# A change to a kernel

A Trainium2 kernel in Tile. Each change is traced through the code before it is run; then its result is given, and at the end why.

## The inputs

From the reference program:

~~~python
kernel_name = 'mk_seq_preln_d2_jaxref_r8_fac3f7'
~~~

The reference program's inputs, by name, type and shape:

~~~text
L0_attn_x: float32 [4, 1024, 128]
L0_attn_wq: float32 [128, 128]
L0_attn_bq: float32 [128]
L0_attn_wk: float32 [128, 128]
L0_attn_bk: float32 [128]
L0_attn_wv: float32 [128, 128]
L0_attn_bv: float32 [128]
L0_attn_wo: float32 [128, 128]
L0_attn_bo: float32 [128]
L0_attn_gamma: float32 [128]
L0_attn_beta: float32 [128]
L0_ffn_w1_w: float32 [512, 128]
L0_ffn_w1_s: float32 [512]
L0_ffn_w2_w: float32 [512, 128]
L0_ffn_w2_s: float32 [512]
L0_ffn_h1_w: float32 [512, 512]
L0_ffn_h1_s: float32 [512]
L0_ffn_h2_w: float32 [512, 512]
L0_ffn_h2_s: float32 [512]
L0_ffn_w3_w: float32 [128, 512]
L0_ffn_w3_s: float32 [128]
L1_attn_Wq: float32 [128, 128]
L1_attn_Wk: float32 [128, 128]
L1_attn_Wv: float32 [128, 128]
L1_attn_Wg: float32 [128, 128]
L1_attn_Wgk1: float32 [128, 16]
L1_attn_Wgk2: float32 [16, 128]
L1_attn_bgk2: float32 [128]
L1_attn_g_norm_w: float32 [16]
L1_attn_Wo: float32 [128, 128]
L1_ffn_W1: float32 [128, 32]
L1_ffn_b1: float32 [32]
L1_ffn_W2: float32 [32, 8]
L1_ffn_b2: float32 [8]
L1_ffn_Wa: float32 [8, 128, 512]
L1_ffn_Wb: float32 [8, 512, 128]
~~~

## The kernel

This version passes the check below. Parts that the changes do not touch are left out, as marked.

~~~python
import math
from collections import deque
from contextlib import ExitStack
import concourse.bass as bass
import concourse.tile as tile
from concourse import mybir
from concourse.masks import make_identity
F32 = mybir.dt.float32
F32R = mybir.dt.float32r
I32 = mybir.dt.int32
AF = mybir.ActivationFunctionType
ALU = mybir.AluOpType
AX = mybir.AxisListType
PSUM = bass.MemoryType.PSUM
P = 128
B, S, E = 4, 1024, 128
NT = B * S // P
TPB = S // P
EPS = 1e-5
class Block:
    def __init__(self, ctx: ExitStack, tc: tile.TileContext, ins, out):
        self.tc, self.nc, self.ins, self.out = tc, tc.nc, ins, out
        nc = self.nc
        self.const = ctx.enter_context(tc.tile_pool(name="const", bufs=1))
        self.xs = self.ctile([P, NT, E], "xs")
        self.ident = self.ctile([P, P], "ident")
        make_identity(nc, self.ident)
        self.mhalf = self.ctile([P, 16], "mhalf")
        nc.gpsimd.memset(self.mhalf, -0.5)
    def ctile(self, shape, name, dtype=F32):
        return self.const.tile(shape, dtype, name=name, tag=name)
    def load_x(self, x):
        src = x.rearrange("b s e -> (b s) e").rearrange("(n p) e -> p n e", p=P)
        h = TPB // 2
        for n in range(0, NT, h):
            self.nc.sync.dma_start(self.xs[:, n : n + h, :], src[:, n : n + h, :])
    def row_bcast(self, src, name):
        t = self.ctile([P, src.shape[0]], name)
        self.nc.sync.dma_start(t, src.partition_broadcast(P))
        return t
    def load(self, src, name):
        t = self.ctile(list(src.shape), name)
        self.nc.sync.dma_start(t, src)
        return t
    def load_later_weights(self):
        nc, ins = self.nc, self.ins
        self.ffn0_w, self.ffn0_s = {}, {}
        for name in ("w1", "w2", "h1", "h2", "w3"):
            w = ins[f"L0_ffn_{name}_w"]
            self.ffn0_w[name] = t = self.ctile([P, w.shape[0] // P, w.shape[1]], f"{name}_nat")
            nc.sync.dma_start(t, w.rearrange("(c p) i -> p c i", p=P))
            with nc.allow_non_contiguous_dma(reason="at most 512 words"):
                self.ffn0_s[name] = self.load(
                    ins[f"L0_ffn_{name}_s"].rearrange("(c p) -> p c", p=P), f"{name}_s"
                )
        self.gla_w = {
            name: self.load(ins[f"L1_attn_{name}"], f"g{name}")
            for name in ("Wq", "Wk", "Wv", "Wg", "Wgk1", "Wgk2")
        }
        heads = 8
        wo = ins["L1_attn_Wo"].rearrange("(h j) e -> j h e", h=heads)
        self.gla_w["Wo"] = t = self.ctile([P, E], "gWo")
        for j in range(wo.shape[0]):
            nc.sync.dma_start(t[j * heads : (j + 1) * heads, :], wo[j])
        self.gla_w["bgk2"] = self.load(ins["L1_attn_bgk2"].unsqueeze(1), "gbgk2")
        self.gla_w["g_norm_w"] = self.row_bcast(ins["L1_attn_g_norm_w"], "gg_norm_w")
        self.moe_w = {
            "W1": self.load(ins["L1_ffn_W1"], "mW1"),
            "b1": self.load(ins["L1_ffn_b1"].unsqueeze(1), "mb1"),
            "W2": self.load(ins["L1_ffn_W2"], "mW2"),
            "b2": self.row_bcast(ins["L1_ffn_b2"], "mb2"),
        }
    def norm_stats(self, pool, src, n):
        nc = self.nc
        st = pool.tile([P, n, 6], F32, name="ln_st", tag=f"ln_st{n}")
        mv = pool.tile([P, n, 2], F32, name="ln_mv", tag=f"ln_mv{n}")
        rs = pool.tile([P, n], F32, name="ln_rs", tag=f"ln_rs{n}")
        for i in range(n):
            nc.vector.bn_stats(st[:, i, :], src[:, i, :])
        for i in range(n):
            nc.vector.bn_aggr(mv[:, i, :], st[:, i, :])
        nc.vector.tensor_scalar(rs, mv[:, :, 1], EPS, None, ALU.add)
        nc.gpsimd.tensor_tensor(rs, rs, self.mhalf[:, :n], ALU.pow)
        return mv, rs
    def norm_apply(self, dst, src, mv, rs, i):
        self.nc.vector.tensor_scalar(
            dst, src, mv[:, i, 0:1], rs[:, i : i + 1], ALU.subtract, ALU.mult
        )
    def attention(self):
        tc, nc, ins, xs, ident = self.tc, self.nc, self.ins, self.xs, self.ident
        NC, D, T = 16, 8, 64
        NSET = 2
        NT2 = 4
        KH = 512
        scale = 1.0 / math.sqrt(D)
        with ExitStack() as ctx:
            cp = ctx.enter_context(tc.tile_pool(name="a_const", bufs=1))
            batchp = ctx.enter_context(tc.tile_pool(name="a_batch", bufs=2))
            work = ctx.enter_context(tc.tile_pool(name="a_work", bufs=2))
            expp = ctx.enter_context(tc.tile_pool(name="a_exp", bufs=5))
            ps_big = ctx.enter_context(tc.tile_pool(name="a_psb", bufs=3, space=PSUM))
            ps_acc = ctx.enter_context(tc.tile_pool(name="a_psa", bufs=1, space=PSUM))
            ps_misc = ctx.enter_context(tc.tile_pool(name="a_psm", bufs=1, space=PSUM))
            def ct(shape, name, dtype=F32):
                return cp.tile(shape, dtype, name=name, tag=name)
            wpad = {}
            for key in ("wq", "wk"):
                nat = ct([P, NC, D], f"{key}_nat")
                nc.sync.dma_start(nat, ins[f"L0_attn_{key}"].rearrange("i (c d) -> i c d", d=D))
                wp = ct([P, NC, 4, D], f"{key}_pad")
                nc.vector.tensor_copy(wp, nat.unsqueeze(2).to_broadcast([P, NC, 4, D]))
                wpad[key] = wp.rearrange("p c r d -> p c (r d)")
# ... lines 113 to 152 left out
            def misc():
                return ps_misc.tile([P, 512], F32, name="misc", tag="misc")
            def prepare(hf):
                bt = {}
                for key in ("q", "k"):
                    bt[key] = batchp.tile([P, NSET, NC, T], F32R, name=f"{key}{hf}", tag=key)
                bt["v"] = vaug[hf % 2]
                bt["xnb"] = batchp.tile([P, NT2, E], F32, name=f"xnb{hf}", tag="xnb")
                xn = batchp.tile([P, NT2, E], F32, name=f"xn{hf}", tag="xn", bufs=1)
                xnT = batchp.tile([P, NT2 * P], F32, name=f"xnT{hf}", tag="xnT", bufs=1)
                x_h = xs[:, hf * NT2 : (hf + 1) * NT2, :]
                got = {}
                def stats():
                    got["ln"] = self.norm_stats(work, x_h, NT2)
                def apply():
                    for n in range(NT2):
                        self.norm_apply(xn[:, n, :], x_h[:, n, :], *got["ln"], n)
                    nc.gpsimd.tensor_tensor(
                        bt["xnb"], xn, bo_b.unsqueeze(1).to_broadcast([P, NT2, E]), ALU.add
                    )
                def turn():
                    ps = misc()
                    for n in range(NT2):
                        nc.tensor.transpose(ps[:, n * P : (n + 1) * P], xn[:, n, :], ident)
                    nc.scalar.copy(xnT, ps)
                def project(key, c0):
# ... lines 179 to 190 left out
                    raw = work.tile([P, 4, NSET, T], F32, name="raw", tag="raw")
# ... lines 192 to 198 left out
                    hi = work.tile([P, 4, NSET, T], F32R, name="hi", tag="hi")
# ... lines 200 to 230 left out
            def maxima(s, bt, i):
                mTs[s] = mT = work.tile([P, NC * T], F32R, name="mT", tag="mT")
                qf = bt["q"][:, i].rearrange("p c t -> p (c t)")
                kf = bt["k"][:, i].rearrange("p c t -> p (c t)")
                nm = work.tile([P, 2, 8, 4], F32, name="nm", tag="nm")
                def step(n, jp):
                    ch, kh = n // 2, n % 2
                    ps = ps_big.tile([P, 2, KH], F32, name="mx", tag="big")
# ... lines 239 to 250 left out
                def place(h):
                    mp = mxpad[h]
                    def turn():
                        ps = misc()
                        for c in range(4):
                            nc.tensor.transpose(ps[:, c * P : (c + 1) * P], mp[:, c, :], ident)
                        nc.scalar.copy(mT[:, h * KH : (h + 1) * KH], ps)
                    sl = slice(4 * h, 4 * h + 4)
                    least = work.tile([P, 4, 4], F32, name="least", tag="least")
                    nc.vector.tensor_tensor(least, nm[:, 0, sl, :], nm[:, 1, sl, :], ALU.min)
                    hi = work.tile([P, 4, 4], F32R, name="mhi", tag="mhi")
# ... lines 262 to 274 left out
            def finish(hf, i, qh, oacc, ctok, xnb):
                got = {}
                def evacuate():
                    got["o"] = work.tile([P, KH], F32, name="o", tag="o", bufs=1)
                    nc.scalar.copy(got["o"], oacc)
                def normalize():
# ... lines 281 to 286 left out
                    rc = work.tile([P, 4, 4], F32, name="rc", tag="rc")
# ... lines 288 to 298 left out
                def project():
                    ps = misc()
                    for h in range(2):
                        nc.tensor.transpose(ps[:, h * P : (h + 1) * P], ctok[:, h, :], ident)
                    ctxT = work.tile([P, 2 * P], F32, name="ctxT", tag="ctxT")
                    nc.scalar.copy(ctxT, ps[:, : 2 * P])
                    got["cT"] = ctxT
                def output():
# ... lines 307 to 315 left out
                    y = work.tile([P, 2, E], F32, name="y", tag="y")
# ... lines 317 to 324 left out
                def residual():
                    y = got["y"]
                    z = work.tile([P, 2, E], F32, name="z", tag="z")
                    for h in range(2):
                        self.norm_apply(z[:, h, :], y[:, h, :], *got["ln"], h)
                    n0 = hf * NT2 + 2 * i
                    xt = xs[:, n0 : n0 + 2, :]
                    def row(t):
                        return t.unsqueeze(1).to_broadcast([P, 2, E])
                    nc.gpsimd.tensor_tensor(z, z, row(gamma_b), ALU.mult)
                    nc.gpsimd.tensor_tensor(z, z, row(beta_b), ALU.add)
                    nc.gpsimd.tensor_tensor(xt, xt, z, ALU.add)
# ... lines 337 to 340 left out
            def weighted(pend):
                for j in range(4):
                    nc.tensor.matmul(
                        pend["oacc"][32 * j : 32 * j + 32, :],
                        pend["v"][:, j, pend["ch"], :],
                        pend["p"][j // 2][:, j % 2, :],
                        start=pend["ch"] == 0,
                        stop=pend["ch"] == 7,
                    )
                if pend["ch"] == 7:
                    pend["finish"]()
# ... lines 352 to 357 left out
            LEAD = 10
            def all_maxima():
                for s, (hf, i) in enumerate(sets):
                    while i == 0 and ahead:
                        ahead.popleft()[1]()
                    yield from maxima(s, halves[hf], i)
# ... lines 364 to 374 left out
            def others():
                for queue in (after, ahead):
                    if queue:
                        banks, f = queue.popleft()
                        f()
                        if banks:
                            return
            pend = None
            for s, (hf, i) in enumerate(sets):
# ... lines 384 to 389 left out
                ctok = work.tile([P, 2, E], F32, name="ctok", tag="ctok")
                for qh in range(2):
                    oacc = ps_acc.tile([P, KH], F32, name="oacc", tag="oacc")
                    for ch in range(8):
                        mT = mTs[s]
                        pt = []
                        for jp in range(2):
                            ps = ps_big.tile([P, 2, KH], F32, name="sc", tag="big")
                            for jj in range(2):
                                rows = slice(32 * (2 * jp + jj), 32 * (2 * jp + jj) + 32)
                                nc.tensor.matmul(
# ... lines 401 to 403 left out
                                    start=True,
                                    stop=False,
                                )
                            for jj in range(2):
                                rows = slice(32 * (2 * jp + jj), 32 * (2 * jp + jj) + 32)
                                nc.tensor.matmul(
                                    ps[:, jj, :],
                                    ones[rows, :],
                                    mT[rows, qh * KH : (qh + 1) * KH],
                                    start=False,
                                    stop=True,
                                )
                            pr = expp.tile([P, 2, KH], F32, name="pr", tag="pr")
                            nc.scalar.activation(pr, ps, AF.Exp, scale=scale)
                            pt.append(pr)
                            next(follow, None)
                            if jp:
                                if pend:
                                    weighted(pend)
                            else:
                                others()
                        pend = dict(
                            oacc=oacc, v=cur["v"][:, 4 * i : 4 * i + 4], ch=ch, p=pt,
                            finish=(lambda a=(hf, i, qh, oacc, ctok, cur["xnb"]): finish(*a))
                            if ch == 7 else None,
                        )
            manual.__exit__(None, None, None)
            weighted(pend)
            while after:
                after.popleft()[1]()
    def turned_norm(self, pool, ps_pool, src, tag, n, keep=None):
        nc = self.nc
        mv, rs = self.norm_stats(pool, src, n)
        xn = keep
        if xn is None:
            xn = pool.tile([P, n, E], F32, name=f"{tag}n", tag=f"{tag}n")
        out = pool.tile([P, n * P], F32, name=f"{tag}T", tag=f"{tag}T")
        for h in range(0, n, 4):
            ps = ps_pool.tile([P, 512], F32, name=f"{tag}ps", tag="turn")
            for k in range(4):
                self.norm_apply(xn[:, h + k, :], src[:, h + k, :], mv, rs, h + k)
                nc.tensor.transpose(ps[:, k * P : (k + 1) * P], xn[:, h + k, :], self.ident)
            nc.vector.tensor_copy(out[:, h * P : (h + 4) * P], ps)
        return out
    def ffn0(self):
        tc, nc, xs, ident = self.tc, self.nc, self.xs, self.ident
        FC, TB = 4, 512
        w_nat = self.ffn0_w
        with ExitStack() as ctx:
            cp = ctx.enter_context(tc.tile_pool(name="f_const", bufs=1))
            work = ctx.enter_context(tc.tile_pool(name="f_work", bufs=2))
            ps_t = ctx.enter_context(tc.tile_pool(name="f_pst", bufs=2, space=PSUM))
            ps_m = ctx.enter_context(tc.tile_pool(name="f_psm", bufs=6, space=PSUM))
            wT = {}
            for name in ("w1", "w2", "h1", "h2", "w3"):
                nat = w_nat[name]
                oc_n, ic_n = nat.shape[1], nat.shape[2] // P
                t = cp.tile([P, ic_n, oc_n * P], F32, name=f"{name}T", tag=f"{name}T")
                for ic in range(ic_n):
                    ps = ps_t.tile([P, 512], F32, name="wps", tag="turn")
                    for oc in range(oc_n):
                        nc.tensor.transpose(
                            ps[:, oc * P : (oc + 1) * P], nat[:, oc, ic * P : (ic + 1) * P], ident
                        )
                    nc.any.tensor_copy(t[:, ic, :], ps[:, : oc_n * P])
                wT[name] = t
            sc = self.ffn0_s
            def linear(name, src, oc):
                ps = ps_m.tile([P, TB], F32, name="mm", tag="mm")
                n = wT[name].shape[1]
                for ic in range(n):
                    nc.tensor.matmul(
                        ps,
                        wT[name][:, ic, oc * P : (oc + 1) * P],
                        src[:, ic, :],
                        start=ic == 0,
                        stop=ic == n - 1,
                    )
                return ps
            def col(name, oc):
                return sc[name][:, oc : oc + 1]
            n_blocks = B * S // TB
            turned = self.turned_norm(work, ps_t, xs[:, 0:4, :], "f", 4)
            for blk in range(n_blocks):
                xT = turned.unsqueeze(1)
                h = work.tile([P, FC, TB], F32, name="h", tag="h")
                for oc in range(FC):
                    gate = linear("w1", xT, oc)
                    val = linear("w2", xT, oc)
                    sg = work.tile([P, TB], F32, name="sg", tag="sg")
                    nc.scalar.activation(sg, gate, AF.Silu, scale=col("w1", oc))
                    nc.vector.scalar_tensor_tensor(
                        h[:, oc, :], val, col("w2", oc), sg, ALU.mult, ALU.mult
                    )
                if blk + 1 < n_blocks:
                    n1 = 4 * (blk + 1)
                    turned = self.turned_norm(work, ps_t, xs[:, n1 : n1 + 4, :], "f", 4)
                for name in ("h1", "h2"):
                    g = work.tile([P, FC, TB], F32, name=f"g_{name}", tag=f"g_{name}")
                    for oc in range(FC):
                        ps = linear(name, h, oc)
                        nc.scalar.activation(g[:, oc, :], ps, AF.Gelu, scale=col(name, oc))
                    h = g
                ps = linear("w3", h, 0)
                yT = work.tile([P, TB], F32, name="yT", tag="yT")
                nc.vector.tensor_scalar(yT, ps, col("w3", 0), None, ALU.mult)
                self.add_turned(ps_t, yT, 4 * blk)
    def add_turned(self, ps_pool, yT, n0):
        nc = self.nc
        ps = ps_pool.tile([P, 512], F32, name="yps", tag="turn")
        for k in range(4):
            nc.tensor.transpose(ps[:, k * P : (k + 1) * P], yT[:, k * P : (k + 1) * P], self.ident)
        xt = self.xs[:, n0 : n0 + 4, :]
        nc.vector.tensor_tensor(xt, ps.rearrange("p (k e) -> p k e", k=4), xt, ALU.add)
    def gla(self):
        tc, nc, xs, ident = self.tc, self.nc, self.xs, self.ident
        H, HK, HV, GLR, HB = 8, 16, 16, 16, 512
        NH = S // HB
        with ExitStack() as ctx:
            cp = ctx.enter_context(tc.tile_pool(name="g_const", bufs=1))
            batchp = ctx.enter_context(tc.tile_pool(name="g_batch", bufs=2))
            work = ctx.enter_context(tc.tile_pool(name="g_work", bufs=2))
            ps_t = ctx.enter_context(tc.tile_pool(name="g_pst", bufs=2, space=PSUM))
            ps_v = ctx.enter_context(tc.tile_pool(name="g_psv", bufs=4, space=PSUM))
            ps_o = ctx.enter_context(tc.tile_pool(name="g_pso", bufs=1, space=PSUM))
            def ct(shape, name):
                return cp.tile(shape, F32, name=name, tag=name)
            nat = self.gla_w
            wgk1, wgk2, wo = nat["Wgk1"], nat["Wgk2"], nat["Wo"]
            bgk, gn_row = nat["bgk2"], nat["g_norm_w"]
            eps = ct([P, 1], "geps")
            nc.vector.memset(eps, EPS)
            wg = ct([P, HV, H], "gWg_p")
            nc.vector.tensor_copy(wg, nat["Wg"].rearrange("i (h j) -> i j h", h=H))
            wv_rep = ct([P, HV, H, HK], "gWv_rep")
            nc.vector.tensor_copy(
                wv_rep,
                nat["Wv"].rearrange("i (h j) -> i j h", h=H).unsqueeze(3)
                .to_broadcast([P, HV, H, HK]),
            )
            sel = ct([P, 4, 4, H], "gsel")
            nc.vector.memset(sel, 0.0)
            for a in range(4):
                nc.vector.tensor_reduce(
                    sel[:, a, a, :], ident.rearrange("p (h k) -> p h k", k=HK), AX.X, ALU.add
                )
            hmask = ct([P, H], "ghmask")
            nc.vector.tensor_reduce(
                hmask, ident.rearrange("p (j h) -> p h j", h=H), AX.X, ALU.add
            )
            mean = ct([P, HV, H], "gmean")
# ... lines 555 to 562 left out
            def bank(name):
                return ps_t.tile([P, HB], F32, name=name, tag="turn")
            def prepare(b):
                n0 = b * TPB
                xT = self.turned_norm(batchp, ps_t, xs[:, n0 : n0 + TPB, :], "g", TPB)
                qT = batchp.tile([P, S], F32, name="qT", tag="qT")
                kT = batchp.tile([P, S], F32, name="kT", tag="kT")
                dec = batchp.tile([P, S], F32, name="dec", tag="dec")
                low = work.tile([P, S], F32, name="low", tag="low", bufs=1)
                nc.scalar.preload_act_table_set("natural_log_exp_and_others")
                for hb in range(NH):
                    cols = slice(hb * HB, (hb + 1) * HB)
                    ps = bank("qps")
                    nc.tensor.matmul(ps, nat["Wq"], xT[:, cols], start=True, stop=True)
                    nc.scalar.mul(qT[:, cols], ps, HK ** -0.5)
                    ps = bank("kps")
                    nc.tensor.matmul(ps, nat["Wk"], xT[:, cols], start=True, stop=True)
                    nc.scalar.copy(kT[:, cols], ps)
                    ps = bank("lps")
                    nc.tensor.matmul(ps[:GLR], wgk1, xT[:, cols], start=True, stop=True)
                    lr = work.tile([GLR, HB], F32, name="lr", tag="lr")
                    nc.vector.tensor_copy(lr, ps[:GLR])
                    ps = bank("zps")
                    nc.tensor.matmul(ps, wgk2, lr, start=True, stop=True)
                    nc.vector.tensor_scalar(low[:, cols], ps, bgk, 0.0, ALU.add, ALU.min)
                    nc.scalar.activation(dec[:, cols], ps, AF.Abs, bias=bgk)
                nc.scalar.activation(dec, dec, AF.Exp, scale=-1.0)
                nc.scalar.activation(dec, dec, AF.Ln, bias=1.0)
                nc.gpsimd.tensor_tensor(low, low, dec, ALU.subtract)
                nc.scalar.activation(dec, low, AF.Exp, scale=1.0 / 16.0)
                return xT, qT, kT, dec
            cur = prepare(0)
            for b in range(B):
                xT, qT, kT, dec = cur
                acc = [ps_o.tile([P, HB], F32, name=f"acc{hb}", tag=f"acc{hb}") for hb in range(NH)]
                def gather(a, qhs):
                    for hb in range(NH):
                        for jq in range(4):
                            nc.tensor.matmul(
                                acc[hb][32 * jq : 32 * jq + 32, :],
                                sel[:, a].rearrange("p a h -> p (a h)"),
                                qhs[jq][:, hb * HB : (hb + 1) * HB],
                                start=a == 0,
                                stop=a == 3,
                            )
                pend = None
                for a in range(4):
                    qhs = []
                    for jq in range(4):
                        j = 4 * jq + a
                        kv = work.tile([P, S], F32, name="kv", tag="kv")
                        for hb in range(NH):
                            cols = slice(hb * HB, (hb + 1) * HB)
                            vr = ps_v.tile([P, HB], F32, name="vr", tag="vr")
# ... lines 617 to 624 left out
                        hs = work.tile([P, S], F32, name="hs", tag="hs")
                        nc.vector.tensor_tensor_scan(hs, dec, kv, 0.0, ALU.mult, ALU.add)
                        qh = work.tile([P, S], F32, name="qh", tag="qh", bufs=8)
# ... lines 628 to 632 left out
                if b + 1 < B:
                    cur = prepare(b + 1)
                gather(*pend)
                gated = work.tile([P, S], F32, name="gated", tag="gated")
                rms = work.tile([P, S], F32, name="rms", tag="rms", bufs=1)
                for hb in range(NH):
                    cols = slice(hb * HB, (hb + 1) * HB)
                    nc.scalar.activation(rms[:, cols], acc[hb], AF.Square)
                    ps = bank("ms")
                    nc.tensor.matmul(
                        ps, mean.rearrange("p j h -> p (j h)"), rms[:, cols], start=True, stop=True
                    )
                    nc.scalar.activation(rms[:, cols], ps, AF.Ln, bias=eps)
                nc.scalar.activation(rms, rms, AF.Exp, scale=-0.5)
                for hb in range(NH):
                    cols = slice(hb * HB, (hb + 1) * HB)
                    nc.vector.scalar_tensor_tensor(
                        gated[:, cols], acc[hb], gn, rms[:, cols], ALU.mult, ALU.mult
                    )
                    ps = bank("gps")
                    nc.tensor.matmul(
                        ps, wg.rearrange("p j h -> p (j h)"), xT[:, cols], start=True, stop=True
                    )
                    sg = work.tile([P, HB], F32, name="sg", tag="sg")
                    nc.scalar.activation(sg, ps, AF.Silu)
                    nc.gpsimd.tensor_tensor(gated[:, cols], gated[:, cols], sg, ALU.mult)
                    ps = bank("ops")
                    for k in range(4):
                        lo = hb * HB + k * P
                        nc.tensor.matmul(
                            ps[:, k * E : (k + 1) * E],
                            gated[:, lo : lo + P],
                            wo,
                            start=True,
                            stop=True,
                        )
                    n0 = b * TPB + 4 * hb
                    xt = xs[:, n0 : n0 + 4, :]
                    nc.vector.tensor_tensor(xt, ps.rearrange("p (k e) -> p k e", k=4), xt, ALU.add)
    def moe(self):
        tc, nc, ins, xs = self.tc, self.nc, self.ins, self.xs
        Z, K, RH, FF, FC, TB = 8, 3, 32, 512, 4, 512
        with ExitStack() as ctx:
            cp = ctx.enter_context(tc.tile_pool(name="m_const", bufs=1))
            batchp = ctx.enter_context(tc.tile_pool(name="m_batch", bufs=2))
            work = ctx.enter_context(tc.tile_pool(name="m_work", bufs=2))
            ps_t = ctx.enter_context(tc.tile_pool(name="m_pst", bufs=2, space=PSUM))
            ps_h = ctx.enter_context(tc.tile_pool(name="m_psh", bufs=4, space=PSUM))
            ps_z = ctx.enter_context(tc.tile_pool(name="m_psz", bufs=2, space=PSUM))
            def ct(shape, name, dtype=F32):
                return cp.tile(shape, dtype, name=name, tag=name)
            w1, b1, w2, b2 = (self.moe_w[k] for k in ("W1", "b1", "W2", "b2"))
            before = ct([P, Z, Z], "mbefore")
            nc.vector.memset(before, 0.0)
            zone = ct([P, Z], "mzone")
            rank_no = ct([P, K, Z], "mrank_no")
            for e in range(Z):
                if e:
                    nc.vector.memset(before[:, e, :e], 1.0)
                nc.vector.memset(zone[:, e : e + 1], float(e * P))
            for k in range(K):
                nc.vector.memset(rank_no[:, k, :], float(k))
            row_i = ct([P, 1], "mrow_i", I32)
            nc.gpsimd.iota(row_i, [[0, 1]], base=0, channel_multiplier=1)
            row_f = ct([P, 1], "mrow_f")
            nc.vector.tensor_copy(row_f, row_i)
            wa_rows = ins["L1_ffn_Wa"].rearrange("e d f -> (e d) f")
            wb_rows = ins["L1_ffn_Wb"].rearrange("e (p c) d -> (e p) (c d)", c=FC)
            def route(b, xT):
                pooled = work.tile([P, 1], F32, name="pooled", tag="pooled")
                nc.vector.tensor_reduce(pooled, xT, AX.X, ALU.add)
                ps = ps_t.tile([P, 512], F32, name="r1", tag="turn")
                nc.tensor.matmul(ps[:RH, 0:1], w1, pooled, start=True, stop=True)
                hid = work.tile([RH, 1], F32, name="hid", tag="hid")
                nc.scalar.activation(hid, ps[:RH, 0:1], AF.Tanh, bias=b1, scale=1.0 / S)
                hid_all = work.tile([RH, P], F32, name="hid_all", tag="hid_all")
                nc.vector.tensor_copy(hid_all, hid.to_broadcast([RH, P]))
                ps = ps_t.tile([P, 512], F32, name="r2", tag="turn")
                nc.tensor.matmul(ps[:, :Z], hid_all, w2, start=True, stop=True)
                lg = work.tile([P, Z], F32, name="lg", tag="lg")
                nc.vector.tensor_tensor(lg, ps[:, :Z], b2, ALU.add)
                nmax = work.tile([P, 1], F32, name="nmax", tag="nmax")
                nc.vector.tensor_reduce(nmax, lg, AX.X, ALU.max, negate=True)
                pr = work.tile([P, Z], F32, name="pr", tag="pr")
                nc.scalar.activation(pr, lg, AF.Exp, bias=nmax)
                tot = work.tile([P, 1], F32, name="tot", tag="tot")
# ... lines 719 to 723 left out
                gt = work.tile([P, Z, Z], F32, name="gt", tag="gt")
                eq = work.tile([P, Z, Z], F32, name="eq", tag="eq")
# ... lines 726 to 729 left out
                rank = work.tile([P, Z], F32, name="rank", tag="rank")
                nc.vector.tensor_reduce(rank, gt, AX.X, ALU.add)
                hot = work.tile([P, K, Z], F32, name="hot", tag="hot")
# ... lines 733 to 735 left out
                pick = work.tile([P, K, Z], F32, name="pick", tag="pick")
# ... lines 737 to 739 left out
                wt = work.tile([P, K], F32, name="wt", tag="wt")
# ... lines 741 to 747 left out
                at = work.tile([P, K], F32, name="at", tag="at")
                nc.vector.tensor_reduce(at, hot, AX.X, ALU.add)
                nc.vector.tensor_scalar(at, at, row_f, None, ALU.add)
                at_i = work.tile([P, K], I32, name="at_i", tag="at_i")
                nc.vector.tensor_copy(at_i, at)
                zones = []
                for k in range(K):
                    wa = batchp.tile([P, FF], F32, name=f"wa{k}", tag=f"wa{k}")
                    wb = batchp.tile([P, FC * E], F32, name=f"wb{k}", tag=f"wb{k}")
# ... lines 757 to 766 left out
            def prepare(b):
                x_b = xs[:, b * TPB : (b + 1) * TPB, :]
                xn = batchp.tile([P, TPB, E], F32, name="xn", tag="xn")
                xT = self.turned_norm(batchp, ps_t, x_b, "m", TPB, keep=xn)
                zones = route(b, xT)
                nc.gpsimd.tensor_tensor(x_b, x_b, xn, ALU.add)
                return xT, zones
            dst = self.out.rearrange("b s e -> (b s) e").rearrange("(n p) e -> p n e", p=P)
            cur = prepare(0)
            for b in range(B):
                xT, zones = cur
                for hb in range(S // TB):
                    zT = ps_z.tile([P, TB], F32, name="zT", tag="zT")
                    steps = [(k, fc) for k in range(K) for fc in range(FC)]
                    pend = []
                    def down():
                        n, g = pend.pop(0)
                        k, fc = steps[n]
                        nc.tensor.matmul(
                            zT,
                            zones[k][1][:, fc * E : (fc + 1) * E],
                            g,
                            start=n == 0,
                            stop=n == len(steps) - 1,
                        )
                    for n, (k, fc) in enumerate(steps):
                        ps = ps_h.tile([P, TB], F32, name="up", tag="up")
                        nc.tensor.matmul(
                            ps,
                            zones[k][0][:, fc, :],
                            xT[:, hb * TB : (hb + 1) * TB],
                            start=True,
                            stop=True,
                        )
                        g = work.tile([P, TB], F32, name="g", tag="g", bufs=4)
                        nc.scalar.activation(g, ps, AF.Gelu_apprx_tanh)
                        pend.append((n, g))
                        if len(pend) > 2:
                            down()
                    if hb == 0 and b + 1 < B:
                        cur = prepare(b + 1)
                    while pend:
                        down()
                    zS = work.tile([P, TB], F32, name="zS", tag="zS")
                    nc.vector.tensor_copy(zS, zT)
                    n0 = b * TPB + 4 * hb
                    self.add_turned(ps_t, zS, n0)
                    nc.sync.dma_start(dst[:, n0 : n0 + 4, :], xs[:, n0 : n0 + 4, :])
def tile_block(tc, ins, out):
    with ExitStack() as ctx:
        k = Block(ctx, tc, ins, out)
        k.load_x(ins["L0_attn_x"])
        k.attention()
        k.ffn0()
        k.gla()
        k.moe()
_INS = [
    "L0_attn_x", "L0_attn_wq", "L0_attn_bq", "L0_attn_wk", "L0_attn_bk", "L0_attn_wv",
    "L0_attn_bv", "L0_attn_wo", "L0_attn_bo", "L0_attn_gamma", "L0_attn_beta",
    "L0_ffn_w1_w", "L0_ffn_w1_s", "L0_ffn_w2_w", "L0_ffn_w2_s", "L0_ffn_h1_w", "L0_ffn_h1_s",
    "L0_ffn_h2_w", "L0_ffn_h2_s", "L0_ffn_w3_w", "L0_ffn_w3_s",
    "L1_attn_Wq", "L1_attn_Wk", "L1_attn_Wv", "L1_attn_Wg", "L1_attn_Wgk1", "L1_attn_Wgk2",
    "L1_attn_bgk2", "L1_attn_g_norm_w", "L1_attn_Wo",
    "L1_ffn_W1", "L1_ffn_b1", "L1_ffn_W2", "L1_ffn_b2", "L1_ffn_Wa", "L1_ffn_Wb",
]
def kernel(**inputs):
    import numpy as np
    import concourse.bacc as bacc
    from concourse.bass_utils import run_bass_kernel_spmd
    nc = bacc.Bacc("TRN2", target_bir_lowering=False, num_devices=1)
    arrays, args = {}, {}
    for name in _INS:
        a = np.ascontiguousarray(inputs[name])
        arrays[f"in_{name}"] = a
        args[name] = nc.dram_tensor(
            f"in_{name}", a.shape, mybir.dt.from_np(a.dtype), kind="ExternalInput"
        ).ap()
    out = nc.dram_tensor("out_0", (B, S, E), F32, kind="ExternalOutput").ap()
    with tile.TileContext(nc) as tc:
        tile_block(tc, args, out)
    r = run_bass_kernel_spmd(nc, [arrays], core_ids=[0])
    return r.results[0]["out_0"]
~~~

## The check

Each version is built for the chip and then run in the instruction-level simulator with its race detector on. The run must end, and the outputs must be finite and agree with the reference within bounds. A version can fail by a data race, a semaphore race, a deadlock, NaN or inf, wrong values, a read of memory that it has not written, or a refusal by the build. The simulator fills memory that was never written with NaN and refuses most reads of bytes that still belong to an earlier tile. Tile gives a tile its slot at its first write; tiles of one tag take their slots in the order in which the code first writes them, while other ready work may be reordered; a deadlock over slots is found when the kernel is built. The race detector takes semaphore waits and drains, with what follows from them, as order. Queue order serves between TensorE's matmuls and transposes, except in the row-tile case below; on another engine it does not order a compute instruction's write after an earlier compute instruction's read, whatever the distance. It also counts as data races, when nothing orders them, two engines on one PSUM bank and 32-partition quadrant, reads included; two matmuls from different row tiles of one tiling mode into one bank and quadrant; and two Pool instructions in which different Q7 cores both read or both write the same 16 partitions, the cores being counted from each operand's start partition. A wait on an engine's compute instruction covers its earlier compute instructions. Most reads of SBUF or PSUM bytes last written under another tensor's name are refused, padding included.

## Change 1, to the kernel above

~~~diff
--- before.py
+++ after.py
@@ -59,11 +59,13 @@
         }
         heads = 8
         wo = ins["L1_attn_Wo"].rearrange("(h j) e -> j h e", h=heads)
+        self.gla_w["Wo_nat"] = self.load(ins["L1_attn_Wo"], "gWo_nat")
         self.gla_w["Wo"] = t = self.ctile([P, E], "gWo")
         for j in range(wo.shape[0]):
             nc.sync.dma_start(t[j * heads : (j + 1) * heads, :], wo[j])
         self.gla_w["bgk2"] = self.load(ins["L1_attn_bgk2"].unsqueeze(1), "gbgk2")
         self.gla_w["g_norm_w"] = self.row_bcast(ins["L1_attn_g_norm_w"], "gg_norm_w")
+        self.mild = self.ctile([1, 1], "mild", I32)
         self.moe_w = {
             "W1": self.load(ins["L1_ffn_W1"], "mW1"),
             "b1": self.load(ins["L1_ffn_b1"].unsqueeze(1), "mb1"),
@@ -445,7 +447,7 @@
                 nc.tensor.transpose(ps[:, k * P : (k + 1) * P], xn[:, h + k, :], self.ident)
             nc.vector.tensor_copy(out[:, h * P : (h + 4) * P], ps)
         return out
-    def ffn0(self):
+    def ffn0(self, behind=None):
         tc, nc, xs, ident = self.tc, self.nc, self.xs, self.ident
         FC, TB = 4, 512
         w_nat = self.ffn0_w
@@ -508,6 +510,8 @@
                 yT = work.tile([P, TB], F32, name="yT", tag="yT")
                 nc.vector.tensor_scalar(yT, ps, col("w3", 0), None, ALU.mult)
                 self.add_turned(ps_t, yT, 4 * blk)
+                if behind and blk % 2:
+                    behind(blk // 2, ps_t)
     def add_turned(self, ps_pool, yT, n0):
         nc = self.nc
         ps = ps_pool.tile([P, 512], F32, name="yps", tag="turn")
@@ -669,6 +673,262 @@
                     n0 = b * TPB + 4 * hb
                     xt = xs[:, n0 : n0 + 4, :]
                     nc.vector.tensor_tensor(xt, ps.rearrange("p (k e) -> p k e", k=4), xt, ALU.add)
+    MILD = 60.0
+    C = 128
+    def gla_decay_setup(self, cp):
+        nc = self.nc
+        self.g_keep = cp.tile([P, S // self.C, self.C], F32, name="g_keep", tag="g_keep")
+        nc.gpsimd.memset(self.g_keep, 1.0)
+        nc.gpsimd.memset(self.g_keep[:, :, 0:1], 0.0)
+        self.g_xT = cp.tile([P, B, S], F32, name="g_xT", tag="g_xT")
+        self.g_sum = cp.tile([P, B, S], F32, name="g_sum", tag="g_sum")
+    def gla_decay(self, b, pool, ps_pool):
+        nc, GLR, HB = self.nc, 16, 512
+        nat = self.gla_w
+        bgk = nat["bgk2"]
+        xT = self.g_xT[:, b]
+        src = self.xs[:, b * TPB : (b + 1) * TPB, :]
+        low = pool.tile([P, S], F32, name="low", tag="low", bufs=1)
+        dec = pool.tile([P, S], F32, name="dec", tag="dec", bufs=1)
+        for hb in range(S // HB):
+            cols = slice(hb * HB, (hb + 1) * HB)
+            mv, rs = self.norm_stats(pool, src[:, 4 * hb : 4 * hb + 4, :], 4)
+            xn = pool.tile([P, 4, E], F32, name="dn", tag="dn")
+            ps = ps_pool.tile([P, HB], F32, name="dps", tag="turn")
+            for k in range(4):
+                self.norm_apply(xn[:, k, :], src[:, 4 * hb + k, :], mv, rs, k)
+                nc.tensor.transpose(ps[:, k * P : (k + 1) * P], xn[:, k, :], self.ident)
+            nc.vector.tensor_copy(xT[:, cols], ps)
+            ps = ps_pool.tile([P, HB], F32, name="lps", tag="turn")
+            nc.tensor.matmul(ps[:GLR], nat["Wgk1"], xT[:, cols], start=True, stop=True)
+            lr = pool.tile([GLR, HB], F32, name="lr", tag="lr")
+            nc.vector.tensor_copy(lr, ps[:GLR])
+            ps = ps_pool.tile([P, HB], F32, name="zps", tag="turn")
+            nc.tensor.matmul(ps, nat["Wgk2"], lr, start=True, stop=True)
+            nc.vector.tensor_scalar(low[:, cols], ps, bgk, 0.0, ALU.add, ALU.min)
+            nc.scalar.activation(dec[:, cols], ps, AF.Abs, bias=bgk)
+        nc.scalar.activation(dec, dec, AF.Exp, scale=-1.0)
+        nc.scalar.activation(dec, dec, AF.Ln, bias=1.0)
+        nc.gpsimd.tensor_tensor(low, low, dec, ALU.subtract)
+        nc.vector.tensor_tensor_scan(
+            self.g_sum[:, b], self.g_keep.rearrange("p c t -> p (c t)"), low, 0.0, ALU.mult, ALU.add
+        )
+    def gla_flag(self, pool, ps_pool):
+        nc = self.nc
+        ends = self.g_sum.rearrange("p b (c t) -> p b c t", t=self.C)[:, :, :, self.C - 1]
+        least = pool.tile([P, 1], F32, name="gleast", tag="gleast")
+        nc.vector.tensor_reduce(least, ends, AX.XY, ALU.min)
+        ps = ps_pool.tile([P, 512], F32, name="fps", tag="turn")
+        nc.tensor.matmul(ps[0:1, :P], least, self.ident, start=True, stop=True)
+        all_least = pool.tile([1, 1], F32, name="gall", tag="gall")
+        nc.vector.tensor_reduce(all_least, ps[0:1, :P], AX.X, ALU.min)
+        nc.vector.tensor_scalar(self.mild, all_least, -16.0 * self.MILD, None, ALU.is_ge)
+    def gla_chunked(self):
+        tc, nc, xs, ident = self.tc, self.nc, self.xs, self.ident
+        H, HK, HV, HB, C = 8, 16, 16, 512, self.C
+        NH, NCH, PC = S // HB, S // C, HB // C
+        with ExitStack() as ctx:
+            cp = ctx.enter_context(tc.tile_pool(name="c_const", bufs=1))
+            batchp = ctx.enter_context(tc.tile_pool(name="c_batch", bufs=2))
+            work = ctx.enter_context(tc.tile_pool(name="c_work", bufs=2))
+            ps_t = ctx.enter_context(tc.tile_pool(name="c_pst", bufs=2, space=PSUM))
+            ps_a = ctx.enter_context(tc.tile_pool(name="c_psa", bufs=2, space=PSUM))
+            ps_o = ctx.enter_context(tc.tile_pool(name="c_pso", bufs=2, space=PSUM))
+            def ct(shape, name):
+                return cp.tile(shape, F32, name=name, tag=name)
+            nat = self.gla_w
+            eps = ct([P, 1], "ceps")
+            nc.vector.memset(eps, EPS)
+            hmask = ct([P, H], "chmask")
+            nc.vector.tensor_reduce(
+                hmask, ident.rearrange("p (h k) -> p h k", k=HK), AX.X, ALU.add
+            )
+            own = ct([P, H, HV], "cown")
+            nc.vector.tensor_copy(own, hmask.unsqueeze(2).to_broadcast([P, H, HV]))
+            mean = ct([P, P], "cmean")
+            nc.vector.tensor_scalar(
+                mean, own.rearrange("p h j -> p (h j)"), 1.0 / HV, None, ALU.mult
+            )
+            parity = ct([P, 2], "cparity")
+            nc.vector.tensor_reduce(
+                parity, hmask.rearrange("p (a b) -> p b a", b=2), AX.X, ALU.add
+            )
+            seen = ct([P, C], "cseen")
+            nc.vector.memset(seen, 1.0)
+            nc.gpsimd.affine_select(
+                out=seen, in_=seen, pattern=[[1, C]], compare_op=ALU.is_ge, fill=0.0,
+                base=0, channel_multiplier=-1,
+            )
+            jm = ct([P, HV], "cjm")
+            nc.vector.tensor_reduce(jm, ident.rearrange("p (h j) -> p j h", h=H), AX.X, ALU.add)
+            nc.vector.tensor_tensor(jm, jm, nat["g_norm_w"], ALU.mult)
+            gn = ct([P, 1], "cgn")
+            nc.vector.tensor_reduce(gn, jm, AX.X, ALU.add)
+            vpads = [ct([P, NCH, 4, 2, 2 * HV], f"cvpad{i}") for i in range(2)]
+            for t in vpads:
+                nc.gpsimd.memset(t, 0.0)
+            def bank(name):
+                return ps_t.tile([P, HB], F32, name=name, tag="turn")
+            nc.scalar.preload_act_table_set("natural_log_exp_and_others")
+            def prepare(b):
+                xT, g = self.g_xT[:, b], self.g_sum[:, b]
+                grow = batchp.tile([P, S], F32, name="grow", tag="grow")
+                nc.scalar.activation(grow, g, AF.Exp, scale=1.0 / 16.0)
+                shrink = batchp.tile([P, S], F32, name="shrink", tag="shrink", bufs=1)
+                nc.scalar.activation(shrink, g, AF.Exp, scale=-1.0 / 16.0)
+                qg = batchp.tile([P, S], F32, name="qg", tag="qg")
+                kg = batchp.tile([P, S], F32, name="kg", tag="kg")
+                q2 = batchp.tile([P, NCH, 2, C], F32, name="q2", tag="q2")
+                ktok = batchp.tile([P, NCH, P], F32, name="ktok", tag="ktok")
+                vp = vpads[b % 2]
+                for hb in range(NH):
+                    cols = slice(hb * HB, (hb + 1) * HB)
+                    ps = bank("qps")
+                    nc.tensor.matmul(ps, nat["Wq"], xT[:, cols], start=True, stop=True)
+                    nc.vector.scalar_tensor_tensor(
+                        qg[:, cols], ps, HK ** -0.5, grow[:, cols], ALU.mult, ALU.mult
+                    )
+                    ps = bank("kps")
+                    nc.tensor.matmul(ps, nat["Wk"], xT[:, cols], start=True, stop=True)
+                    nc.vector.tensor_tensor(kg[:, cols], ps, shrink[:, cols], ALU.mult)
+                    for par in range(2):
+                        nc.scalar.mul(
+                            q2[:, PC * hb : PC * hb + PC, par, :],
+                            qg[:, cols].rearrange("p (c t) -> p c t", t=C),
+                            parity[:, par : par + 1],
+                        )
+                    ps = bank("vps")
+                    for c in range(PC):
+                        lo = hb * HB + c * C
+                        nc.tensor.matmul(
+                            ps[:, c * P : (c + 1) * P], xT[:, lo : lo + C], nat["Wv"],
+                            start=True, stop=True,
+                        )
+                    pv = ps.rearrange("p (c a b j) -> p c a b j", c=PC, a=4, b=2)
+                    for par in range(2):
+                        nc.scalar.copy(
+                            vp[:, PC * hb : PC * hb + PC, :, par, par * HV : (par + 1) * HV],
+                            pv[:, :, :, par, :],
+                        )
+                    ps = bank("tps")
+                    for c in range(PC):
+                        lo = hb * HB + c * C
+                        nc.tensor.transpose(ps[:, c * P : (c + 1) * P], kg[:, lo : lo + C], ident)
+                    nc.scalar.copy(
+                        ktok[:, PC * hb : PC * hb + PC, :],
+                        ps.rearrange("p (c n) -> p c n", c=PC),
+                    )
+                return xT, grow, qg, kg, q2, ktok, vp
+            def scores(cur, m):
+                xT, grow, qg, kg, q2, ktok, vp = cur
+                res = []
+                for half in range(2):
+                    ps = ps_a.tile([P, 2, 2, 2, C], F32, name="att", tag="att")
+                    for cc in range(2):
+                        ch = 2 * m + cc
+                        for h in range(2):
+                            rows = slice(32 * (2 * half + h), 32 * (2 * half + h) + 32)
+                            nc.tensor.matmul(
+                                ps[:, h, cc].rearrange("p b t -> p (b t)"),
+                                kg[rows, ch * C : (ch + 1) * C],
+                                q2[rows, ch].rearrange("p b t -> p (b t)"),
+                                start=True,
+                                stop=True,
+                            )
+                    att = work.tile([P, 2, 2, 2, C], F32, name="att_s", tag="att_s", bufs=4)
+                    nc.vector.tensor_tensor(
+                        att.rearrange("p h c b t -> p (h c b) t"),
+                        ps.rearrange("p h c b t -> p (h c b) t"),
+                        seen.unsqueeze(1).to_broadcast([P, 8, C]),
+                        ALU.mult,
+                    )
+                    res.append(att)
+                return res
+            cur = prepare(0)
+            for b in range(B):
+                xT, grow, qg, kg, q2, ktok, vp = cur
+                state = None
+                att_next = scores(cur, 0)
+                for hb in range(NH):
+                    acc = ps_o.tile([P, HB], F32, name="acc", tag="acc")
+                    for c in range(PC):
+                        ch = PC * hb + c
+                        if ch % 2 == 0:
+                            att = att_next
+                            att_next = scores(cur, ch // 2 + 1) if ch + 2 < NCH else None
+                        out = acc[:, c * C : (c + 1) * C]
+                        if ch + 1 < NCH:
+                            ps = bank("wps")
+                            nc.tensor.matmul(
+                                ps[:, :P],
+                                ktok[:, ch],
+                                vp[:, ch].rearrange("p a b (d j) -> p a (b d) j", j=HV)[:, :, ::3],
+                                start=True,
+                                stop=True,
+                            )
+                        if state is not None:
+                            nc.tensor.matmul(
+                                out, state, qg[:, ch * C : (ch + 1) * C], start=True, stop=False
+                            )
+                        for par in range(2):
+                            for hp in range(4):
+                                nc.tensor.matmul(
+                                    out[32 * hp : 32 * hp + 32],
+                                    vp[:, ch, hp, par, :],
+                                    att[hp // 2][:, hp % 2, ch % 2, par, :],
+                                    start=state is None and par == 0,
+                                    stop=par == 1,
+                                )
+                        if ch + 1 < NCH:
+                            end = grow[:, ch * C + C - 1 : ch * C + C]
+                            new = work.tile([P, P], F32, name="state", tag="state", bufs=3)
+                            if state is None:
+                                nc.vector.scalar_tensor_tensor(
+                                    new, ps[:, :P], end, own.rearrange("p h j -> p (h j)"),
+                                    ALU.mult, ALU.mult,
+                                )
+                            else:
+                                add = work.tile([P, P], F32, name="add", tag="add")
+                                nc.vector.scalar_tensor_tensor(
+                                    add, ps[:, :P], end, own.rearrange("p h j -> p (h j)"),
+                                    ALU.mult, ALU.mult,
+                                )
+                                nc.vector.scalar_tensor_tensor(
+                                    new, state, end, add, ALU.mult, ALU.add
+                                )
+                            state = new
+                    if hb == 0 and b + 1 < B:
+                        cur_next = prepare(b + 1)
+                    cols = slice(hb * HB, (hb + 1) * HB)
+                    sq = work.tile([P, HB], F32, name="sq", tag="sq")
+                    nc.scalar.activation(sq, acc, AF.Square)
+                    ps = bank("ms")
+                    nc.tensor.matmul(ps, mean, sq, start=True, stop=True)
+                    nc.scalar.activation(sq, ps, AF.Ln, bias=eps)
+                    gps = bank("gps")
+                    nc.tensor.matmul(gps, nat["Wg"], xT[:, cols], start=True, stop=True)
+                    sg = work.tile([P, HB], F32, name="sg", tag="sg")
+                    nc.scalar.activation(sg, gps, AF.Exp, scale=-1.0)
+                    nc.scalar.activation(sg, sg, AF.Ln, bias=1.0)
+                    nc.vector.scalar_tensor_tensor(sg, sq, 0.5, sg, ALU.mult, ALU.add)
+                    nc.scalar.activation(sg, sg, AF.Exp, scale=-1.0)
+                    gated = work.tile([P, HB], F32, name="gated", tag="gated")
+                    nc.vector.scalar_tensor_tensor(gated, acc, gn, sg, ALU.mult, ALU.mult)
+                    nc.vector.tensor_tensor(gated, gated, gps, ALU.mult)
+                    ps = bank("ops")
+                    for k in range(4):
+                        nc.tensor.matmul(
+                            ps[:, k * E : (k + 1) * E],
+                            gated[:, k * P : (k + 1) * P],
+                            nat["Wo_nat"],
+                            start=True,
+                            stop=True,
+                        )
+                    n0 = b * TPB + 4 * hb
+                    xt = xs[:, n0 : n0 + 4, :]
+                    nc.vector.tensor_tensor(xt, ps.rearrange("p (k e) -> p k e", k=4), xt, ALU.add)
+                if b + 1 < B:
+                    cur = cur_next
     def moe(self):
         tc, nc, ins, xs = self.tc, self.nc, self.ins, self.xs
         Z, K, RH, FF, FC, TB = 8, 3, 32, 512, 4, 512
@@ -817,9 +1077,24 @@
         k = Block(ctx, tc, ins, out)
         k.load_x(ins["L0_attn_x"])
         k.attention()
-        k.ffn0()
-        k.gla()
-        k.moe()
+        with ExitStack() as decay:
+            cp = decay.enter_context(tc.tile_pool(name="d_const", bufs=1))
+            k.gla_decay_setup(cp)
+            with ExitStack() as front:
+                pool = front.enter_context(tc.tile_pool(name="d_work", bufs=2))
+                k.ffn0(lambda b, ps: k.gla_decay(b, pool, ps))
+                ps = front.enter_context(tc.tile_pool(name="d_ps", bufs=1, space=PSUM))
+                k.gla_flag(pool, ps)
+            mild = tc.nc.values_load(
+                k.mild,
+                skip_runtime_bounds_check_because="it is the result of a comparison: 0 or 1",
+            )
+            with tc.If(mild > 0) as cmp:
+                k.gla_chunked()
+                k.moe()
+            with cmp.Else():
+                k.gla()
+                k.moe()
 _INS = [
     "L0_attn_x", "L0_attn_wq", "L0_attn_bq", "L0_attn_wk", "L0_attn_bk", "L0_attn_wv",
     "L0_attn_bv", "L0_attn_wo", "L0_attn_bo", "L0_attn_gamma", "L0_attn_beta",
~~~

### Trace

**1. The diff, hunk by hunk.**
- `load_later_weights`: a second copy of `Wo` goes to const tag `gWo_nat` (512 B per partition), plus `mild`, a [1,1] int32 tile.
- `ffn0(behind)`: calls `gla_decay` after odd blocks, passing `ps_t` (tag `turn`, 2 banks).
- `gla_decay_setup`, `gla_decay`, `gla_flag`: `g_keep` 4 KiB, `g_xT` 16 KiB, `g_sum` 16 KiB, work tiles in `d_work`, one bank in `d_ps`.
- `gla_chunked`: pools `c_*`, with PSUM tags `turn`, `att`, `acc`.
- `tile_block`: `values_load` of `mild`, `tc.If` with the chunked path, `Else` with the old one; `moe` is built in both.

**2. Space.** The old `gla` now runs above `d_const`, so it is added in bytes.
- Const: `xs` 16384, `ident` and `mhalf` 576, FFN weights 22528 plus scales 160, GLA and MoE weights about 4000. Total about 43650.
- `d_const`: 4096 + 16384 + 16384 = 36864.
- `g_const`: about 9800, `gWv_rep` being 8192 of it.
- `g_batch`: 5 × 4096 × 2 plus statistics 576 = 41536.
- `g_work`: low 4096, lr 4096, kv 8192, hs 8192, qh 32768, gated 8192, rms 4096, sg 4096 = 73728.

The sum is about 205600 against about 212,800, so it fits by some 7 KiB; hidden constants there are small. `d_work` is closed by then. FFN time is about 43 + 36 + 22 + 64 + 16 = 181 KiB, and the chunked path about the same.

PSUM: FFN 2+6. Chunked: `turn` 2, `att` is 1024 words = 2 banks × 2 slots = 4, `acc` 2, total 8. `d_ps` opens after `ffn0` has closed its pools.

**3. Does `gla_decay` read finished rows?** There are 4096/512 = 8 blocks. At `blk` 1 the rows 4–7 have just been added by `add_turned`, and `behind(0)` reads rows 0–7. At `blk` 3 it reads 8–15, at `blk` 7 it reads 24–31. The look-ahead `turned` only reads the next block. Each `turn` tile (`dps`, `lps`, `zps`) is read before a second successor needs its slot, so two slots suffice. `low` becomes min(z,0) − ln(1+e^−|z|), the log sigmoid. `zps` is read by VectorE and ScalarE; Tile serializes a same-bank pair of two engines within a tensor.

**4. The scan and flag.** `g_keep` is 1 with 0 at each chunk's first column, so `g_sum` restarts every 128 columns. Both Pool memsets cover the same partitions per core, and Tile orders the overlap. `ends` is [P,4,8], reduced by min to [P,1]; the matmul with `ident` writes `ps[0:1, :P]`, and only those words are read. `mild` receives 1 or 0 before `values_load`. The threshold −960 over 16 bounds the exponent at 60, so `shrink` stays near 1e26 and fp32 products stay finite, including the masked upper triangle times 0.

**5. Constants of the chunked path.** `hmask` is head membership, p//16. `parity` views heads as (a b) and sums a, giving head mod 2. `seen` keeps t − p ≥ 0, key on the partition and query on the free axis, which is causal. `jm` marks p mod 16, so `gn` is the norm weight for p mod 16. `mean` is 1/16 inside one head. All are in (h j) order, and `Wo_nat`, `Wg` and `Wv` are in that order too.

**6. `vpads`: are unwritten columns read?** Both tiles are fully zeroed. `prepare` writes only `par * HV : (par + 1) * HV`, so the other half remains zero every trip. For batch 2 the writes to `vpads[0]` follow batch 0's reads through tracked dependencies.

**7. `scores`: different row tiles in one bank?** For `half` 0, h=0 uses rows 0–31 into `ps[:, 0, cc]`, bank 0; h=1 uses rows 32–63 into bank 1. `cc` picks half of a bank, from one row tile. `half` 1 uses rows 64 and 96 in another slot. A reused slot waits for VectorE's read of the whole tile. The second `start=True` in a bank clears bits, not data (the Trainium skill, PSUM page), and nothing accumulates there. This suspicion closes.

**8. `acc` accumulation.**
- ch 0: `state` is None, so par 0 starts in each quadrant and par 1 adds.
- ch 1: the state matmul with `start=True` covers all four quadrants of its columns; eight K=128 matmuls then add on bits it set.
- ch 4: a new `acc` begins with the state matmul.
- ch 7: no new state.

Could ch 1's start cut ch 0's group? It clears the bank's bits, so order matters; two TensorE instructions in a bank of one tensor keep queue order, and ch 0's group is issued whole before. All use the full 128 rows, so no row tiles clash.

**9. The state product.** `vp[:, ch].rearrange("p a b (d j) -> p a (b d) j", j=HV)[:, :, ::3]`: b stride 32, d stride 16, so the merged index has stride 16, count 4; indices 0 and 3 are (0,0) and (1,1), exactly the written halves. The moving operand is [P,4,2,16], 128 elements, and the output `ps[:, :P]` holds 128. The dimensions differ in number, and the printed lines contain no other such matmul. The element counts agree and three free dims are encodable (the SBUF page of the Trainium skill gives 4-D operands). Whether the builder insists on equal ranks is open, and stays a risk.

New state = state·e^(g_end) + (kᵀv)·e^(g_end)·`own`, the correct recurrence.

**10. Slots and deadlock.** `att_s` has 4 slots: at even ch, m is in use and m+1 is written, over m−1 whose readers are already coded. `state` has 3 with two live. `ms`, `gps`, `ops`: `ops` takes the slot of `ms`, freed by `Ln`; `gps` is freed by the last multiply, and neither waits on `ops`. `prepare(b + 1)` needs batch tiles of b−1, all consumed. `shrink` with one buffer is read inside `prepare` only.

**11. Gate arithmetic and operands.** `sg` ends as exp(−(0.5·ln(ms+eps) + ln(1+e^−g))), which is rsqrt times sigmoid; multiplied by `acc`, `gn` and `gps` it is norm times silu. Each VectorE instruction has at most one PSUM tensor. GpSimd touches only SBUF. `nc.scalar.mul` by `parity[:, par : par + 1]` uses a [P,1] scale, which ACTIVATE takes. The query scale HK^−0.5 is in `qg`.

**12. The branch.** `If` and directly following `Else` match the documented form. Tiles read inside, `xs`, `ident`, `mhalf`, `g_xT`, `g_sum` and the weights, are written before it and live in outer pools; inner pools open and close within each branch. No code follows that could depend on one side.

**13. Weighing.** No race, slot cycle, unwritten read or wrong index was found. The riskiest new access is the bank-wide start in `acc`, closed by `start=state is None and par == 0` together with the state matmul that covers all quadrants. What remains is builder acceptance of the strided moving operand and of the branch. The forecast is a pass.

Verdict before the run: it passes the check (chance of passing: 72 in 100).

### Result

The version passed the check. It also gave the right result on a Trainium2 chip.

## Why change 1 passed

A near version failed with a data race:

~~~text
PsumBankConflict: PSUM bank conflict (core 0): PE WRITE(att_11465) and the earlier PE WRITE(att_11465) both use PSUM bank 4, partitions 0-31, and nothing orders them: the earlier instruction is PE instruction #6134 and engine PE is only synchronized with PE instructions through #6123. PSUM collision: two Tensor Engine matmuls from different row tiles (stationary operands at SBUF partitions 0 and 32, tiling mode 32x128) write the same PSUM bank quadrant (partitions 0-127 and 0-127) without ordering. The PE array runs different row tiles of one tiling mode concurrently; on trn2 this is NRT error 1004 (PSUM_COLLISION) at 4 or more fp32 columns per matmul and silently wrong sums at 1-2 columns.
[cut]
~~~

From that version to this one (the hunks that bear on the fault; 2 others are left out):

~~~diff
--- before.py
+++ after.py
@@ -820,34 +820,41 @@
                     )
                 return xT, grow, qg, kg, q2, ktok, vp
-            def scores(cur, ch):
+            def scores(cur, m):
                 xT, grow, qg, kg, q2, ktok, vp = cur
-                ps = ps_a.tile([P, 4, 2, C], F32, name="att", tag="att")
-                for hp in (0, 2, 1, 3):
-                    rows = slice(32 * hp, 32 * hp + 32)
-                    nc.tensor.matmul(
-                        ps[:, hp].rearrange("p b t -> p (b t)"),
-                        kg[rows, ch * C : (ch + 1) * C],
-                        q2[rows, ch].rearrange("p b t -> p (b t)"),
-                        start=True,
-                        stop=True,
-                    )
-                att = work.tile([P, H, C], F32, name="att_s", tag="att_s", bufs=3)
-                nc.vector.tensor_tensor(
-                    att,
-                    ps.rearrange("p a b t -> p (a b) t"),
-                    seen.unsqueeze(1).to_broadcast([P, H, C]),
-                    ALU.mult,
-                )
-                return att
+                res = []
+                for half in range(2):
+                    ps = ps_a.tile([P, 2, 2, 2, C], F32, name="att", tag="att")
+                    for cc in range(2):
+                        ch = 2 * m + cc
+                        for h in range(2):
+                            rows = slice(32 * (2 * half + h), 32 * (2 * half + h) + 32)
+                            nc.tensor.matmul(
+                                ps[:, h, cc].rearrange("p b t -> p (b t)"),
+                                kg[rows, ch * C : (ch + 1) * C],
+                                q2[rows, ch].rearrange("p b t -> p (b t)"),
+                                start=True,
+                                stop=True,
+                            )
+                    att = work.tile([P, 2, 2, 2, C], F32, name="att_s", tag="att_s", bufs=4)
+                    nc.vector.tensor_tensor(
+                        att.rearrange("p h c b t -> p (h c b) t"),
+                        ps.rearrange("p h c b t -> p (h c b) t"),
+                        seen.unsqueeze(1).to_broadcast([P, 8, C]),
+                        ALU.mult,
+                    )
+                    res.append(att)
+                return res
             cur = prepare(0)
             for b in range(B):
                 xT, grow, qg, kg, q2, ktok, vp = cur
                 state = None
-                att = scores(cur, 0)
+                att_next = scores(cur, 0)
                 for hb in range(NH):
                     acc = ps_o.tile([P, HB], F32, name="acc", tag="acc")
                     for c in range(PC):
                         ch = PC * hb + c
-                        att_next = scores(cur, ch + 1) if ch + 1 < NCH else None
+                        if ch % 2 == 0:
+                            att = att_next
+                            att_next = scores(cur, ch // 2 + 1) if ch + 2 < NCH else None
                         out = acc[:, c * C : (c + 1) * C]
                         if ch + 1 < NCH:
~~~

The riskiest place is `scores`, where K=32 matmuls from different row tiles write one PSUM tile. TensorE queue order does not separate row tiles of one tiling mode; the message says this, and the PSUM skill page says different row tiles may not use one bank at once.

In the near version `ps` is `[P, 4, 2, C]`. Each `ps[:, hp]` holds 256 fp32, or 1 KiB, so `hp` 0 and 1 share a 2 KiB bank and 2 and 3 share the next. The order `for hp in (0, 2, 1, 3)` only spaces them. The message names two PE writes to one tile, `att_11465`, in bank 4, with stationary operands at partitions 0 and 32. Those are `hp` 0 and 1.

In the passing version `ps` is `[P, 2, 2, 2, C]`. In `ps[:, h, cc]`, `h` steps 512 fp32, exactly one bank, and `cc` steps half a bank. `rows` depends on `half` and `h`, not on `cc`, so each bank gets two matmuls from one row tile. Rows 64 and 96 write the next `att` tile. With `ps_a` at `bufs=2`, a slot returns only after the VectorE multiply by `seen` has read it, which orders later row tiles behind earlier ones.

The chip gave the right result for this version; the near version on a chip is not run.

The trace in hindsight. The forecast was right. Step 7 decided it: it put h=0 in bank 0, h=1 in bank 1, kept `cc` within one row tile, and closed slot reuse with VectorE's read. Step 13 ranked the `acc` start as the riskiest access; the near failure instead lies in the `att` layout that step 7 had closed. Step 9's doubt over the `[:, :, ::3]` moving operand, and step 13's over the branch, were guesses about the builder; the build accepted both. Step 2 allowed for hidden constants.

To carry over. When K=32 matmuls from several row tiles of one tiling mode write the same quadrants of one PSUM tile, compute the bank of every output slice and give each row tile its own bank until a wait or an explicit drain orders the reuse; spacing the matmuls apart in the TensorE queue does not order them.
